# A change to a kernel

A Trainium2 kernel in raw Bass. Each change is traced through the code before it is run; then its result is given, and at the end why.

## The inputs

From the reference program:

~~~python
kernel_name = 'mk_gnn_ffn_d1_gnn_r8_b69f6c'
~~~

The reference program's inputs, by name, type and shape:

~~~text
x: float32 [6250, 256]
src: int32 [106250]
dst: int32 [106250]
edge_attr3_1x1: float32 [106250, 1, 1]
L0_gnn_W: float32 [256, 256]
L0_gnn_w_att_src: float32 [1, 4, 64]
L0_gnn_w_att_dst: float32 [1, 4, 64]
L0_ffn_Wr: float32 [256, 8]
L0_ffn_br: float32 [8]
L0_ffn_W1: float32 [8, 256, 256]
L0_ffn_b1: float32 [8, 256]
L0_ffn_g1: float32 [8, 256]
L0_ffn_be1: float32 [8, 256]
L0_ffn_m1: float32 [8, 256]
L0_ffn_v1: float32 [8, 256]
L0_ffn_W2: float32 [8, 256, 256]
L0_ffn_b2: float32 [8, 256]
L0_ffn_g2: float32 [8, 256]
L0_ffn_be2: float32 [8, 256]
L0_ffn_m2: float32 [8, 256]
L0_ffn_v2: float32 [8, 256]
L0_ffn_Wo: float32 [8, 256, 256]
L0_ffn_bo: float32 [8, 256]
~~~

## The kernel

This version passes the check below. Parts that the changes do not touch are left out, as marked.

~~~python
from contextlib import ExitStack
import concourse.bass as bass
from concourse import mybir
ALU = mybir.AluOpType
ACT = mybir.ActivationFunctionType
AX = mybir.AxisListType
F32 = mybir.dt.float32
I32 = mybir.dt.int32
U32 = mybir.dt.uint32
F32R = mybir.dt.float32r
BF16 = mybir.dt.bfloat16
P = 128
NT = 125
D = 256
KC = D // P
H = 4
# ... lines 17 to 19 left out
TE = 18
WIN = P * TE
TH = TE * H
EX = 8
# ... lines 24 to 34 left out
NATIVE = 3
ROWS_CUT = ((0, 112), (112, NT))
TS = TE + 1
CHUNKS = 4
TC = TE // 2
# ... lines 40 to 43 left out
class Pair:
# ... lines 45 to 47 left out
    def begins(self, d):
        return self.n < d
    def within(self, count):
        return self.n < count
    def tile(self, u):
        return self.n * 2 + u
# ... lines 54 to 64 left out
class Plan:
    def __init__(self, logits, sums, shift_dst, bounds, onehots, residuals, turn, runs=None, low=True):
        self.logits, self.sums, self.shift_dst, self.bounds, self.onehots = logits, sums, shift_dst, bounds, onehots
        self.residuals, self.turn, self.runs, self.low = residuals, turn, runs, low
    def messages(self, s):
        if self.low or self.runs is None:
            return self.sums.get(s + 1, ())
# ... lines 72 to 74 left out
STEADY = Plan(0, dict(SOON), 1, 3, {3: (0,), 4: (1,), 5: (2,), 6: (3,)}, {5: (0,), 6: (1,)}, 7)
PLANS = {0: Plan(0, dict(SOON), 1, 3, {3: (0,), 4: (1,), 5: (2,), 6: (3,)}, {5: (0,), 6: (1,)}, 6, low=False),
         1: Plan(3, {5: (0,), 6: (1, 2, 3)}, 4, 5, {6: (0,), 7: (1, 2, 3)}, {7: (0, 1)}, 8, runs=2, low=False),
         2: Plan(2, {4: (0, 1), 5: (2, 3)}, 3, 4, {5: (0, 1), 6: (2, 3)}, {5: (0,), 6: (1,)}, 7, runs=1, low=False)}
def plan_of(g):
    return PLANS.get(g.n, STEADY) if g is not None else STEADY
def late(g):
    return g is not None and plan_of(g).runs is not None
def before(f, s, steps):
    return (f, s - steps) if s >= steps else (f + -1, s - steps + EX)
class Chain:
    def __init__(self, eng, sem):
        self.eng, self.sem, self.base, self.count = eng, sem, 0, 0
    def start(self, base):
        self.base, self.count = base, 0
    def did(self, ins):
        ins.then_inc(self.sem, 1)
        self.count += 1
    def settle(self, alone=None):
        self.eng.wait_ge(self.sem, self.base + self.count)
        if alone is not None:
            self.eng.sem_inc(alone, 1)
def gnn_ffn_kernel(nc, x, src, dst, dist, W, att_src, att_dst, Wr, br, W1, b1, g1, be1, m1, v1, W2, b2, g2, be2,
# ... lines 98 to 100 left out
    TILES = N // NT
    NP = TILES // 2
    EB = E // NT
    assert NP * 2 * NT == N and EB * NT == E and TILES + 1 <= P and NP >= 4
    EPAD = (-(E + WIN)) % P
    PADDED = E + WIN + EPAD
    with ExitStack() as ctx:
        def sb(name, shape, dt=F32):
            return ctx.enter_context(nc.sbuf_tensor(name, shape, dt))
        def bank(name):
            return ctx.enter_context(nc.psum_tensor(name, [P, 512], F32))
        def sem(name):
            return ctx.enter_context(nc.semaphore(name))
        table = nc.dram_tensor("table", [N, ROW], F32, kind="Internal").ap()
        src_pad = nc.dram_tensor("src_pad", [PADDED], I32, kind="Internal").ap()
        dst_pad = nc.dram_tensor("dst_pad", [PADDED + P], I32, kind="Internal").ap()
# ... lines 117 to 119 left out
        iota = sb("iota", [P, NT])
        base_i = sb("base_i", [P, TILES], I32)
        base = sb("base", [P, TILES])
        node_i = sb("node_i", [P, TILES], I32)
        node = sb("node", [P, TILES])
        ids_i = sb("ids_i", [P, TILES], I32)
        bound_i = sb("bound_i", [P, 1], I32)
# ... lines 127 to 129 left out
        pad_fill = sb("pad_fill", [P, TE], I32)
        neg_fill = sb("neg_fill", [P, TE], I32)
# ... lines 132 to 145 left out
        plan_i = sb("plan_i", [1, P + 1], I32)
        gath = sb("gath", [P, SLOTS, TE, ROW])
        onehot = sb("onehot", [P, CHUNKS, TC, NT], F32R)
        msg_hi = sb("msg_hi", [P, TC, ROW], F32R)
        msg_lo = sb("msg_lo", [P, TC, ROW], F32R)
        onehot_t = sb("onehot_t", [P, 2, WIN], BF16)
        src_win = sb("src_win", [P, WINS, 2, TE], U32)
        dst_win = sb("dst_win", [P, WINS, 2, TE], I32)
        dist_win = sb("dist_win", [P, WINS, 2, TE])
        x_res = sb("x_res", [P, RING, 2, D])
        bounds = sb("bounds", [P, 2, 2, H])
# ... lines 157 to 162 left out
        row_max = sb("row_max", [SEG, 2 * P])
        ed = sb("ed", [P, SEG, TE])
        z = sb("z", [P, 2, SEG * TE])
        lz = z[:, 0, :].rearrange("p (s t) -> p s t", s=SEG)
        rden = sb("rden", [P, 2, H])
        stats = sb("stats", [P, 2, 6])
        mv = sb("mv", [P, 2, 2])
        std = sb("std", [P, 2])
        rstd = sb("rstd", [P, 2])
        t_mv = sb("t_mv", [P, NORMS, 2, 2])
        t_root = sb("t_root", [P, NORMS, 2])
        xn = sb("xn", [P, 2, D])
        x1 = sb("x1", [P, RING, 2, D])
        xT = sb("xT", [P, RING, KC, 2, NT])
        logit_r = sb("logit_r", [P, 2, EX])
        rsub = sb("rsub", [P, 2, EX])
        rexp = sb("rexp", [P, 2, EX])
        rmax = sb("rmax", [P, 2])
        rsum = sb("rsum", [P, 2])
        rinv = sb("rinv", [P, 2])
        gate = sb("gate", [P, RING, 2, EX])
        gate_t = sb("gate_t", [4 * EX, 2, NT], F32R)
# ... lines 185 to 190 stand in the diff
        bankE = [bank("bankE0"), bank("bankE1")]
        bankH1, bankH2, bankY = bank("bankH1"), bank("bankH2"), bank("bankY")
        attn_in, small_in, pads_src = sem("attn_in"), sem("small_in"), sem("pads_src")
        weights_in = sem("weights_in")
        consts = sem("consts")
        dve_step = sem("dve_step")
        fills = sem("fills")
        wx_ready, bn_turned, bn_sum, bn_root, bn_ready = (
            sem("wx_ready"), sem("bn_turned"), sem("bn_sum"), sem("bn_root"), sem("bn_ready"))
        t_x = [sem(f"t_x{i}") for i in range(len(X_GROUPS) - 1)]
        t_var, t_std, t_norm, t_turned, t_xT, t_ft, t_rows = (
            sem("t_var"), sem("t_std"), sem("t_norm"), sem("t_turned"), sem("t_xT"), sem("t_ft"), sem("t_rows"))
        t_kept = sem("t_kept")
        t_stored = [sem(f"t_stored{i}") for i in range(FT)]
        p_all, p_in, p_first, p_coarse, p_block, p_fetched, p_row, p_flag, p_ready = (
            sem("p_all"), sem("p_in"), sem("p_first"), sem("p_coarse"), sem("p_block"), sem("p_fetched"), sem("p_row"),
            sem("p_flag"), sem("p_ready"))
        setup_done = sem("setup_done")
        passed = sem("passed")
        win_in = [sem(f"win_in{i}") for i in range(WINS)]
        x_in = [sem("x_in0"), sem("x_in1")]
        dst_low_in = [sem("dst_low_in0"), sem("dst_low_in1")]
        win_first, low_first = sem("win_first"), sem("low_first")
        low_ready, low_stored = sem("low_ready"), sem("low_stored")
        rows_in = [sem(f"rows_in{i}") for i in range(SLOTS)]
        esrc_kept, rel_ready = sem("esrc_kept"), sem("rel_ready")
        bounds_turned, bounds_kept = sem("bounds_turned"), sem("bounds_kept")
        runs_ready, runs_turned, carry_ready, carry_back = (
            sem("runs_ready"), sem("runs_turned"), sem("carry_ready"), sem("carry_back"))
        onehot_ready, onehotT_ready, edge_done, ed_ready, parts_ready = (
            sem("onehot_ready"), sem("onehotT_ready"), sem("edge_done"), sem("ed_ready"), sem("parts_ready"))
        logit_ready, ex_ready, msg_ready, hi_ready, lo_ready, agg_done = (
            sem("logit_ready"), sem("ex_ready"), sem("msg_ready"), sem("hi_ready"), sem("lo_ready"), sem("agg_done"))
        var_ready, std_ready, xn_ready, xT_done, xT_ready = (
            sem("var_ready"), sem("std_ready"), sem("xn_ready"), sem("xT_done"), sem("xT_ready"))
        route_done, rsub_ready, rexp_ready, gate_ready, gateT_done, gateT_kept = (
            sem("route_done"), sem("rsub_ready"), sem("rexp_ready"), sem("gate_ready"), sem("gateT_done"),
            sem("gateT_kept"))
        bo_ready = sem("bo_ready")
        bias_done, bias_added = sem("bias_done"), sem("bias_added")
        h1_done, h1_kept, h2_done, h2_kept, y_done, y_added = (
            sem("h1_done"), sem("h1_kept"), sem("h2_done"), sem("h2_kept"), sem("y_done"), sem("y_added"))
        out_stored = [sem("out_stored0"), sem("out_stored1")]
        table2 = nc.dram_tensor("table2", [N, ROW], F32, kind="Internal").ap()
        CH = -(-E // P)
        gp_rows = gath[:, 0, 0, :]
        gp_acc = gath[:, 0, 1, :]
        gp_res = gath[:, 0, 2, :]
        gp_dst_row = gath[:, 1, 0, 0:P].bitcast(I32)
# ... lines 240 to 247 left out
        gp_dst = sb("gp_dst", [P, 1], I32)
# ... lines 249 to 268 left out
        low_i = ed[:].rearrange("p s t -> p (s t)")[:, 0:2 * TILES].bitcast(I32).rearrange("p (k a) -> p k a", k=2)
# ... lines 270 to 275 left out
        def area(size):
            nonlocal taken
            taken += size
            assert taken <= XALL
            return setup[:, taken - size:taken]
        ft_rows = area(FT * 2 * ROW).rearrange("p (r u c) -> p r u c", r=FT, u=2)
        dst_all, dst_prev, blk = (area(EB).bitcast(I32) for _ in range(3))
        scr = area(EB)
        dst_and, dst_bf = prep[:, 0:EB].bitcast(I32), prep[:, EB:EB + EB // 2].bitcast(BF16)
        iota_i = prep[:, 1280:1280 + NT].bitcast(I32)
# ... lines 286 to 291 left out
        bo_four, bo_low, bo_i = h1_flat[:, 0:D], h1_flat[:, D:2 * D], h1_flat[:, 2 * D:2 * D + 2].bitcast(I32)
        bo_high = onehot[:, 1, :, :].rearrange("p t n -> p (t n)")[0:4 * EX, 0:D]
        J = TILES + 1
        blk_i = sb("blk_i", [P, 1], I32)
# ... lines 296 to 312 left out
        def load_window(eng, g):
            for u in range(2):
                first = eng.value_load(plan_i[0:1, bass.ds(g.tile(u), 1)], min_val=0, max_val=E)
                for buf, dram, off in ((src_win, src_pad.bitcast(U32), 0), (dst_win, dst_pad, 1), (dist_win, dist_pad, 0)):
                    eng.dma_start(buf[:, g.win, u, :], dram[bass.ds(first + off, WIN)].rearrange("(p t) -> p t", t=TE)
                                  ).then_inc(win_first if g.begins(1) else win_in[g.win], 16)
        def window_here(eng, g):
            if g.begins(1):
# ... lines 321 to 323 left out
        def load_low(eng, a, u):
            first = eng.value_load(plan_i[0:1, bass.ds(a.tile(u), 1)], min_val=0, max_val=E)
            eng.dma_start(onehot_t[:, u, :], dst_low[bass.ds(first, WIN)].rearrange("(a t) -> a t", a=1).broadcast_to([P, WIN])
                          ).then_inc(low_first if a.begins(1) else dst_low_in[u], 16)
        @block.sync
        def _(sp):
# ... lines 330 to 346 left out
            def load_weights():
                for buf, dram in ((w1, W1), (w2, W2), (wo, Wo)):
                    for q in range(4):
                        sp.dma_start(buf[:, q * 4:q * 4 + 4, :], dram.rearrange("e (c k) n -> k (e c) n", k=P)[:, q * 4:q * 4 + 4, :]
                                     ).then_inc(weights_in, 16)
# ... lines 352 to 363 left out
                    sp.sem_inc(res_free, 1)
                sp.wait_ge(sum_free, TILES * CH + 1)
                sp.dma_start(table.rearrange("(a b) c -> a (b c)", a=NT), table2.rearrange("(a b) c -> a (b c)", a=NT)).then_inc(gp_tables, 16)
                sp.dma_start(src_pad[0:N].rearrange("(p j) -> p j", p=NT), ids_i[0:NT, :]).then_inc(gp_tables, 16)
                sp.dma_start(dst_pad[1:1 + N].rearrange("(p j) -> p j", p=NT), ids_i[0:NT, :]).then_inc(gp_tables, 16)
                sp.dma_start(dst_pad[1 + N:1 + N + WIN].rearrange("(a b) -> a b", a=P), neg_fill[:, 0:TE]).then_inc(gp_tables, 16)
                sp.dma_start(dist_pad[0:N].rearrange("(p j) -> p j", p=NT), ones[0:NT, 0:TILES]).then_inc(gp_tables, 16)
                sp.dma_start(dst_low[0:N].rearrange("(p j) -> p j", p=NT), ids_low[0:NT, :]).then_inc(gp_tables, 16)
                sp.dma_start(dst_low[N:N + WIN].rearrange("(a b) -> a b", a=P), pad_low[:, :]).then_inc(gp_tables, 16)
                sp.wait_ge(gp_tables, 16 * 7)
                sp.wait_ge(gp_plan, 1)
                sp.nop().then_inc(setup_done, 1)
            general(sp, path)
            def load_res(g):
                sp.dma_start(x_res[0:NT, g.par, :, :], x_pairs[g.n]).then_inc(x_in[g.par], 16)
            def load_dst_low(a, u):
                sp.wait_ge(edge_done, a.tile(u) - 1)
                load_low(sp, a, u)
            def store(f):
                sp.wait_ge(y_added, f.n * EX + EX)
                sp.dma_start(out_pairs[f.n], x1[0:NT, f.par, :, :]).then_inc(out_stored[f.par], 16)
            for n in range(1, WINS):
# ... lines 386 to 395 stand in the diff
                    load_window(sp, g + WINS)
                if f is not None and not f.begins(1):
                    store(f + -1)
                if a is not None and (a + 1).within(NP):
                    load_dst_low(a + 1, 0)
                if g is not None and (g + 2).within(NP):
                    sp.wait_ge(xn_ready, g.n * 2 + 2)
                    load_res(g + 2)
                if a is not None and (a + 1).within(NP):
                    load_dst_low(a + 1, 1)
            over_stages(NP, first, body)
            store(Pair(NP - 1))
            sp.wait_ge(out_stored[0], 16 * ((NP + 1) // 2))
            sp.wait_ge(out_stored[1], 16 * (NP // 2))
        @block.gpsimd
        def _(pool):
            pool.memset(ident[:], 1.0).then_inc(consts, 1)
            pool.memset(pad_fill[:], 0).then_inc(fills, 1)
            pool.memset(neg_fill[:], -1).then_inc(fills, 1)
            pool.memset(pad_low[:], 255.0).then_inc(fills, 1)
            pool.memset(ones[:], 1.0).then_inc(consts, 1)
            pool.memset(eps_ln[:], LN_EPS).then_inc(consts, 1)
            pool.wait_ge(consts, 3)
            pool.affine_select(out=ident[:], in_=ident[:], compare_op=ALU.is_equal, fill=0.0, base=0,
                               pattern=[[1, P]], channel_multiplier=-1).then_inc(consts, 1)
            pool.iota(iota_i[:], [[1, NT]], base=0, channel_multiplier=0).then_inc(consts, 1)
            pool.iota(base_i[:], [[NT, TILES]], base=0, channel_multiplier=0).then_inc(consts, 1)
            pool.iota(node_i[:], [[NT, TILES]], base=0, channel_multiplier=1).then_inc(consts, 1)
            pool.iota(ids_i[:], [[1, TILES]], base=0, channel_multiplier=TILES).then_inc(consts, 1)
            pool.iota(bound_i[:], [[1, 1]], base=0, channel_multiplier=NT).then_inc(consts, 1)
            pool.iota(bo_i, [[EX, 2]], base=0, channel_multiplier=1).then_inc(consts, 1)
# ... lines 427 to 430 left out
            for l, params in enumerate(((b1, g1, be1, m1, v1), (b2, g2, be2, m2, v2))):
                for i, prm in enumerate(params):
# ... lines 433 to 439 left out
            pool.dma_start(dist_pad[E:E + WIN].rearrange("(a b) -> a b", a=P).bitcast(I32), pad_fill[:, 0:TE]).then_inc(pads_src, 16)
# ... lines 441 to 457 left out
                        pool.sem_inc(passed, 1)
                        pool.indirect_dma_start(gp_rows, None, table, bass.IndirectOffsetOnAxis(gp_src[:, 0:1], 0)).then_inc(max_rows, 16)
                    pool.wait_ge(max_free, j * CH + CH + 1)
                    pool.sem_inc(passed, 1)
                    with pool.Fori(0, CH) as i:
                        pool.wait_ge(sum_free, j * CH + i + 1)
                        pool.dma_start(gp_src[:], src_pad[bass.ds(i * P, P)].rearrange("(p a) -> p a", a=1).bitcast(U32)).then_inc(sum_in, 16)
                        pool.dma_start(gp_dst[:], dst_pad[bass.ds(i * P + 1, P)].rearrange("(p a) -> p a", a=1)).then_inc(sum_in, 16)
                        pool.dma_start(gp_dist[:], dist_pad[bass.ds(i * P, P)].rearrange("(p a) -> p a", a=1)).then_inc(sum_in, 16)
                        pool.dma_start(gp_dst_row, dst_pad[bass.ds(i * P + 1, P)].rearrange("(a e) -> a e", a=1).broadcast_to([P, P])).then_inc(sum_in, 16)
                        pool.wait_ge(sum_in, i * 64 + 64)
                        pool.sem_inc(passed, 1)
                        pool.indirect_dma_start(gp_rows, None, table, bass.IndirectOffsetOnAxis(gp_src[:, 0:1], 0)).then_inc(sum_rows, 16)
                    pool.wait_ge(sum_free, j * CH + CH + 1)
                    pool.sem_inc(passed, 1)
                    pool.inc_swdge_sem([max_in, max_rows, sum_in, sum_rows], [32 * CH, 16 * CH, 64 * CH, 16 * CH], mode="sub")
                    pool.nop().then_inc(tile_go, 1)
                pool.wait_ge(setup_done, 1)
            general(pool, path)
            load_window(pool, Pair(0))
            pool.wait_ge(low_stored, 48)
            for u in range(2):
# ... lines 480 to 518 stand in the diff
            over_pairs(0, NP, gather)
        @block.tensor
        def _(pe):
            pe.wait_ge(consts, 10)
            t_bank = (bankE, [bankB, bankY])
            def turn_x(g):
                pe.wait_ge(t_norm, g.n * 2 + 2)
                if not g.begins(1):
                    pe.wait_ge(t_xT, g.n)
                for u in range(2):
                    for c in range(KC):
                        mm = pe.transpose(bankA[:, (u * KC + c) * NT:(u * KC + c + 1) * NT],
                                          xnt[0:NT, g.par, u, c * P:(c + 1) * P], ident[0:NT, 0:NT])
                mm.then_inc(t_turned, 1)
            def project(g):
                pe.wait_ge(t_xT, g.n + 1)
                if not g.begins(2):
                    pe.wait_ge(t_rows, (g.n - 1) * 2)
                for u in range(2):
                    for c in range(KC):
                        mm = pe.matmul(t_bank[g.par][u][0:NT, 0:ROWX], xT[:, g.par, c, u, :], wx[:, c, :],
                                       start=(c == 0), stop=(c == KC - 1))
# ... lines 541 to 562 left out
            def turn_bounds(f, a):
# ... lines 564 to 566 left out
                for k in range(2):
                    mm = pe.transpose((bankH1 if a.begins(1) else bankA)[0:SEG, k * P:(k + 1) * P], bounds[:, k, :, :].rearrange("p u h -> p (u h)"), ident[:, :])
# ... lines 569 to 573 left out
            def turn_carry(a):
                pe.wait_ge(carry_ready, a.n + 1)
# ... lines 576 to 578 left out
            def to_edges(a):
                if a.begins(1):
# ... lines 581 to 592 left out
            def aggregate(g, c):
                pe.wait_ge(onehot_ready, g.n * CHUNKS + c + 1)
                if c == 0 and not g.begins(1):
                    pe.wait_ge(bias_added, g.n)
                if g.begins(NATIVE):
                    pe.wait_ge(msg_ready, g.n * CHUNKS + c + 1)
                    u, cols = c // 2, (c % 2) * TC
                    for t in range(TC):
                        mm = pe.matmul(bankE[u][0:NT, 0:ROW], onehot[:, c, t, :].bitcast(F32), gath[:, g.slot(u), cols + t, :],
                                       start=(cols + t == 0), stop=(cols + t == TE - 1))
                    mm.then_inc(agg_done, 1)
                    return
                pe.wait_ge(lo_ready, (g.n - NATIVE) * CHUNKS + c + 1)
                u, cols = c // 2, (c % 2) * TC
                for t in range(TC):
                    pe.matmul(bankE[u][0:NT, 0:ROW], onehot[:, c, t, :], msg_hi[:, t, :], start=(cols + t == 0), stop=False)
                    mm = pe.matmul(bankE[u][0:NT, 0:ROW], onehot[:, c, t, :], msg_lo[:, t, :], start=False, stop=(cols + t == TE - 1))
                mm.then_inc(agg_done, 1)
            def turn_x1(g):
                pe.wait_ge(xn_ready, g.n * 2 + 2)
# ... lines 613 to 619 left out
            def route(g):
                pe.wait_ge(xT_ready, g.n + 1)
# ... lines 622 to 632 left out
            def out_bias(f):
                pe.wait_ge(gateT_kept, f.n + 1)
                if f.begins(1):
# ... lines 636 to 639 left out
            def layer(weights, e, operand, target, between):
                for hc in range(KC):
                    for c in range(KC):
# ... lines 643 to 645 left out
                        if hc * KC + c < KC * KC - 1:
                            between()
                return mm
            def layer1(f, e, between):
                if e or not f.begins(1):
                    pe.wait_ge(h1_kept, f.n * EX + e)
                if e == 0:
                    pe.wait_ge(xT_ready, f.n + 1)
                    if f.begins(1):
                        pe.wait_ge(weights_in, 16 * 12)
                layer(w1, e, lambda c: xT[:, f.par, c, :, :].rearrange("p u n -> p (u n)"), bankH1, between).then_inc(h1_done, 1)
            def layer2(f, e, between):
                pe.wait_ge(h1_kept, f.n * EX + e + 1)
                if e or not f.begins(1):
                    pe.wait_ge(h2_kept, f.n * EX + e)
                layer(w2, e, lambda c: h1[:, e % 2, c, :, :].rearrange("p u n -> p (u n)"), bankH2, between).then_inc(h2_done, 1)
            def layer3(f, e, between):
                pe.wait_ge(h2_kept, f.n * EX + e + 1)
                if e or not f.begins(1):
                    pe.wait_ge(y_added, f.n * EX + e)
                for u in range(2):
                    for c in range(KC):
                        mm = pe.matmul(bankY[0:NT, u * D:(u + 1) * D], h2[:, e % 2, c, u, :], wo[:, e * KC + c, :],
                                       start=(c == 0), stop=(c == KC - 1))
                        if u * KC + c < 2 * KC - 1:
                            between()
                mm.then_inc(y_done, 1)
            def nothing():
                pass
            def first(a):
                turn_bounds(None, a)
                for _ in to_edges(a):
                    pass
                ahead = to_edges(a + 1)
                for _ in range(TE):
                    next(ahead)
                turn_runs(a)
                turn_carry(a)
                for _ in ahead:
                    pass
# ... lines 686 to 691 stand in the diff
                        layer1(f, s, nothing)
                        if s == 0:
                            route(f)
                        if s == 2:
                            out_bias(f)
                    if late(g) and s == plan.logits:
# ... lines 698 to 713 stand in the diff
                        for c in plan.sums.get(s, ()):
                            aggregate(g, c)
                    if a is not None and not late(a) and s == 6:
                        turn_runs(a)
                    if a is not None and not late(a) and s == 7:
                        turn_carry(a)
            def path():
                with pe.Fori(0, TILES) as j:
                    pe.wait_ge(tile_go, j + 1)
                    pe.sem_inc(passed, 1)
                    with pe.Fori(0, CH) as i:
                        pe.wait_ge(max_rows, i * 16 + 16)
                        for h in range(H):
                            mm = pe.matmul(bankA[0:NT, h * P:(h + 1) * P], gp_rows[:, D + h:D + h + 1].broadcast_to([P, NT]),
                                           ident[:, :], start=True, stop=True)
                        mm.then_inc(max_spread, 1)
                    with pe.Fori(0, CH) as i:
                        pe.wait_ge(sum_masks, j * CH + i + 1)
                        pe.matmul(bankB[:, 0:2 * H], gp_onehot_t[0:NT, :], gp_edm[0:NT, :], start=True, stop=True).then_inc(sum_edge, 1)
                        pe.wait_ge(sum_msg, j * CH + i + 1)
                        pe.matmul(bankE[0][0:NT, 0:ROW], gp_onehot[:, :], gp_rows[:, :], start=True, stop=True).then_inc(sum_agg, 1)
            general(pe, path)
            over_stages(NP, first, body)
            last = Pair(NP - 1)
            layer2(last, EX - 1, nothing)
            layer3(last, EX - 2, nothing)
            layer3(last, EX - 1, nothing)
        @block.scalar
        def _(act):
# ... lines 743 to 750 left out
            def keep_xT(g):
                act.wait_ge(t_turned, g.n + 1)
                if not g.begins(2):
# ... lines 754 to 757 left out
            def keep_rows(g):
                act.wait_ge(t_ft, g.n * 2 + 2)
                if not g.begins(FT):
# ... lines 761 to 767 left out
            def turn(g):
                root(g)
                keep_xT(g + -2)
                if not g.begins(3):
# ... lines 772 to 780 left out
            def keep_esrc(a):
                if not a.begins(1):
                    act.wait_ge(logit_ready, a.n)
                for u in range(2):
                    act.wait_ge(rows_in[a.slot(u)], (a.tile(u) // SLOTS + 1) * PER_ROWS)
                    ins = act.activation(esrc[:, u * H:(u + 1) * H, 0:TE], gath[:, a.slot(u), :, D:ROW].rearrange("p t h -> p h t"), ACT.Copy)
                ins.then_inc(esrc_kept, 1)
            def keep_bounds(a):
                act.wait_ge(bounds_turned, a.n + 1)
                act.activation(bound_row[:].rearrange("r k e -> r (k e)"), (bankH1 if a.begins(1) else bankA)[0:SEG, 0:2 * P], ACT.Copy).then_inc(bounds_kept, 1)
            def keep_high(g, c):
                act.wait_ge(msg_ready, g.n * CHUNKS + c + 1)
                act.wait_ge(agg_done, g.n * CHUNKS + c)
                cols = (c % 2) * TC
                act.activation(msg_hi[:], gath[:, g.slot(c // 2), cols:cols + TC, :], ACT.Copy).then_inc(hi_ready, 1)
            def exp_logits(g):
                act.wait_ge(logit_ready, g.n + 1)
                for u in range(2):
                    ins = act.activation(gath[:, g.slot(u), :, D:ROW], lz[:, u * H:(u + 1) * H, :].rearrange("p h t -> p t h"), ACT.Exp)
                ins.then_inc(ex_ready, 1)
            def root1(g, u):
                act.wait_ge(var_ready, g.n * 2 + u + 1)
                act.activation(std[0:NT, u:u + 1], mv[0:NT, u, 1:2], ACT.Sqrt, bias=eps_ln[0:NT, :]).then_inc(std_ready, 1)
            def keep_x1T(g):
                act.wait_ge(xT_done, g.n + 1)
                act.activation(xT[:, g.par, :, :, :].rearrange("p c u n -> p (c u n)"), bankA[:, 0:2 * KC * NT], ACT.Copy).then_inc(xT_ready, 1)
            def exp_route(f):
                act.wait_ge(rsub_ready, f.n + 1)
                act.activation(rexp[0:NT, :, :], rsub[0:NT, :, :], ACT.Exp).then_inc(rexp_ready, 1)
# ... lines 810 to 812 left out
            def relu(f, e, l, done, target, source):
                act.wait_ge(done, f.n * EX + e + 1)
                kept = h1_kept if l == 0 else h2_kept
# ... lines 816 to 819 left out
                                         scale=bn_scale[:, l, e * KC + hc:e * KC + hc + 1])
                ins.then_inc(kept, 1)
            def relu1(f, e):
                if e >= 2 or not f.begins(1):
                    act.wait_ge(h2_done, f.n * EX + e - 1)
                relu(f, e, 0, h1_done, h1, bankH1)
            def relu2(f, e):
                if e >= 2 or not f.begins(1):
                    act.wait_ge(y_done, f.n * EX + e - 1)
                relu(f, e, 1, h2_done, h2, bankH2)
            def first(a):
                keep_bounds(a)
                keep_esrc(a)
            def body(f, g, a):
                plan = plan_of(g)
                for s in range(EX + 1):
                    run = f is not None and s < EX
                    if run:
                        relu1(f, s)
                    if g is not None and not late(g) and s == plan.logits:
                        exp_logits(g)
                    if run and s == 0:
# ... lines 842 to 857 stand in the diff
                        keep_esrc(g)
                    if late(g) and s == plan.logits:
                        exp_logits(g)
# ... lines 861 to 868 stand in the diff
                        act.wait_ge(sum_logit, j * CH + i + 1)
                        act.activation(gp_rows[:, D:ROW], gp_l, ACT.Exp).then_inc(sum_ex, 1)
            general(act, path)
            act.wait_ge(bn_ready, 1)
            over_stages(NP, first, body)
            relu2(Pair(NP - 1), EX - 1)
        @block.vector
        def _(dve):
            own = Chain(dve, dve_step)
            dve.wait_ge(consts, 10)
            own.did(dve.tensor_copy(iota[:], iota_i[:]))
            own.did(dve.tensor_copy(base[:], base_i[:]))
            own.did(dve.tensor_copy(node[:], node_i[:]))
            own.did(dve.tensor_copy(bound[:], bound_i[:]))
            own.did(dve.memset(logit[:], -BIG))
            own.did(dve.memset(reset[:], -BIG))
            own.did(dve.memset(row_reset[:], -BIG))
            own.did(dve.memset(row_max[:], -BIG))
            own.did(dve.tensor_scalar(low_i[:, 0, :], node_i[:], 255, None, ALU.bitwise_and))
            own.did(dve.tensor_scalar(low_i[:, 1, :], ids_i[:], 255, None, ALU.bitwise_and))
            own.settle()
            own.did(dve.tensor_copy(node_low[:], low_i[:, 0, :]))
            own.did(dve.tensor_copy(ids_low[:], low_i[:, 1, :]))
            def x_of(g, u):
                if g.begins(2):
                    return x_first[0:NT, g.par, u, :]
                return x_all[0:NT, bass.ds((g.n - 2) * 2 * D + u * D, D)]
            def moments(g):
                if not g.begins(1):
# ... lines 898 to 906 left out
            def norm(g):
# ... lines 908 to 910 left out
                if not g.begins(2):
# ... lines 912 to 1020 left out
            def path():
# ... lines 1022 to 1025 left out
                with dve.Fori(0, TILES) as j:
# ... lines 1027 to 1053 left out
                    with dve.Fori(0, CH) as i:
                        mine.start(tile_base + CH * MAX_STEPS + 3 + i * SUM_STEPS)
                        dve.wait_ge(sum_in, i * 64 + 64)
                        mine.did(dve.tensor_scalar(gp_rel[:], gp_dst[:], base[:, bass.ds(j, 1)], None, ALU.subtract))
                        mine.settle()
                        dve.tensor_scalar(gp_onehot[:], iota[:], gp_rel[:], None, ALU.is_equal)
# ... lines 1060 to 1072 left out
                        rows = gp_rows[:, 0:D].rearrange("e (h c) -> e h c", h=H)
                        dve.tensor_tensor(rows, rows, gp_w.unsqueeze(2).broadcast_to([P, H, DH]), ALU.mult).then_inc(sum_msg, 1)
# ... lines 1075 to 1090 left out
            def shift_dst(a):
                window_here(dve, a)
                here = rel[:, a.par, :, :]
                for u in range(2):
                    own.did(dve.tensor_scalar(here[:, u, :], dst_win[:, a.win, u, :], base[:, a.tile(u):a.tile(u) + 1], None, ALU.subtract))
# ... lines 1096 to 1098 left out
                dve.tensor_copy(bounds[:], here[:, :, 0:TE:TE - 1].rearrange("p u k -> p k u").unsqueeze(3).broadcast_to([P, 2, 2, H])
# ... lines 1100 to 1103 left out
            def row_bounds(a):
                dve.wait_ge(bounds_kept, a.n + 1)
                own.did(dve.tensor_tensor(row_reset[:, 1:2 * P - 1].rearrange("r (k e) -> r k e", k=2), bound_row[:, :, 1:P],
                                          bound_row[:, :, 0:P - 1], ALU.not_equal))
                own.did(dve.tensor_tensor(row_new[:], bound_row[:, 0, 1:P], bound_row[:, 1, 0:P - 1], ALU.not_equal))
                own.settle()
                own.did(dve.tensor_scalar(row_reset[:, 1:2 * P - 1], row_reset[:, 1:2 * P - 1], -BIG, None, ALU.mult))
                own.did(dve.tensor_scalar(row_new[:], row_new[:], -BIG, None, ALU.mult))
            def flat(buf):
                return buf.rearrange("p s t -> p (s t)")
            def runs(a):
                dve.wait_ge(esrc_kept, a.n + 1)
                own.settle()
                dve.tensor_tensor_scan(flat(prefix[:]), reset[:, 0:SEG * TS], flat(esrc), -BIG, ALU.add, ALU.max)
                dve.tensor_tensor_scan(flat(suffix[:])[:, ::-1], reset[:, 1:SEG * TS + 1][:, ::-1], flat(esrc)[:, ::-1], -BIG, ALU.add, ALU.max
                                       ).then_inc(runs_ready, 1)
            def carries(a):
# ... lines 1121 to 1126 left out
                dve.tensor_tensor_scan(row_max[:, P:2 * P][:, ::-1], row_reset[:, P:2 * P][:, ::-1], row_max[:, P:2 * P][:, ::-1], -BIG, ALU.add, ALU.max
                                       ).then_inc(carry_ready, 1)
# ... lines 1129 to 1132 left out
            def make_onehot(a, c):
                u, cols, order = c // 2, (c % 2) * TC, a.n * CHUNKS + c
                if order >= CHUNKS:
                    dve.wait_ge(agg_done, order + 1 - CHUNKS)
                dve.tensor_tensor(onehot[:, c, :, :], iota[:].unsqueeze(1).broadcast_to([P, TC, NT]),
                                  rel[:, a.par, u, cols:cols + TC].unsqueeze(2).broadcast_to([P, TC, NT]), ALU.is_equal).then_inc(onehot_ready, 1)
            def make_onehot_t(g, u):
                if g.begins(1):
# ... lines 1141 to 1145 left out
            def logits(g):
# ... lines 1147 to 1160 left out
                dve.tensor_tensor(lz[:].rearrange("p s t -> p (s t)"), z[:, 0, :], z[:, 1, :], ALU.subtract).then_inc(logit_ready, 1)
            def weigh(g):
                dve.wait_ge(ex_ready, g.n + 1)
# ... lines 1164 to 1167 left out
            def messages(g, c):
                u, cols = c // 2, (c % 2) * TC
                rows = gath[:, g.slot(u), cols:cols + TC, 0:D].rearrange("p t (h c) -> p t h c", h=H)
                dve.tensor_tensor(rows, rows, wgt[:, u * TE + cols:u * TE + cols + TC, :].unsqueeze(3).broadcast_to([P, TC, H, DH]),
                                  ALU.mult).then_inc(msg_ready, 1)
            def low_part(g, c):
                dve.wait_ge(hi_ready, (g.n - NATIVE) * CHUNKS + c + 1)
                whole = gath[:, g.slot(c // 2), (c % 2) * TC:(c % 2 + 1) * TC, :]
                dve.tensor_tensor(msg_lo[:], whole, msg_hi[:].bitcast(F32), ALU.subtract).then_inc(lo_ready, 1)
            def residual(g, u):
                dve.wait_ge(agg_done, g.n * CHUNKS + 2 * u + 2)
# ... lines 1179 to 1183 left out
                if not g.begins(2):
# ... lines 1185 to 1193 left out
                dve.bn_aggr(mv[0:NT, u, :], stats[0:NT, u, :]).then_inc(var_ready, 1)
            def norm1(g, u):
                dve.wait_ge(std_ready, g.n * 2 + u + 1)
                own.did(dve.reciprocal(rstd[0:NT, u:u + 1], std[0:NT, u:u + 1]))
                own.settle()
                dve.tensor_scalar(xn[0:NT, u, :], x1[0:NT, g.par, u, :], mv[0:NT, u, 0:1], rstd[0:NT, u:u + 1],
                                  ALU.subtract, ALU.mult).then_inc(xn_ready, 1)
# ... lines 1201 to 1210 left out
            def gates_sum(f):
                dve.wait_ge(rexp_ready, f.n + 1)
# ... lines 1213 to 1228 left out
            def add_y(f, e):
# ... lines 1230 to 1232 left out
                else:
                    dve.wait_ge(y_added, f.n * EX + e)
# ... lines 1235 to 1238 left out
                ins.then_inc(y_added, 1)
# ... lines 1240 to 1248 left out
            def first(a):
# ... lines 1250 to 1253 left out
                row_bounds(a)
                edge_sum(a)
                for c in range(CHUNKS):
# ... lines 1257 to 1259 left out
                runs(a)
                carries(a)
            def body(f, g, a):
                plan = plan_of(g)
                for s in range(EX + 1):
                    run = f is not None and s < EX
                    if late(g) and s == 0:
                        edge_sum(g)
                    if late(g) and s == plan.logits:
                        carries(g)
                    if g is not None and s == plan.logits:
                        logits(g)
                    if run and s == 0:
                        gates(f)
                    if run and a is not None and s in (0, 2):
                        make_onehot_t(a, s // 2)
                    if g is not None and not late(g) and s == plan.logits:
                        weigh(g)
                    if run and s == 0:
                        gates_sum(f)
                    if g is not None and plan.low:
                        for c in plan.sums.get(s, ()):
                            low_part(g, c)
                    if run and s == 2:
                        add_bias(f)
                    if g is not None:
                        for c in plan.messages(s):
                            messages(g, c)
                    if a is not None and s == plan.shift_dst:
                        shift_dst(a)
                    if g is not None:
# ... lines 1291 to 1297 stand in the diff
                            if u == 1:
                                residual(g, u)
                        if s == max(plan.residuals):
                            norm1(g, 0)
                            norm1(g, 1)
# ... lines 1303 to 1310 stand in the diff
                                residual(g, u)
# ... lines 1312 to 1327 stand in the diff
                        weigh(g)
            over_stages(NP, first, body)
            add_y(Pair(NP - 1), EX - 2)
            add_y(Pair(NP - 1), EX - 1)
INS = ["x", "src", "dst", "edge_attr3_1x1", "L0_gnn_W", "L0_gnn_w_att_src", "L0_gnn_w_att_dst", "L0_ffn_Wr", "L0_ffn_br",
       "L0_ffn_W1", "L0_ffn_b1", "L0_ffn_g1", "L0_ffn_be1", "L0_ffn_m1", "L0_ffn_v1", "L0_ffn_W2", "L0_ffn_b2",
       "L0_ffn_g2", "L0_ffn_be2", "L0_ffn_m2", "L0_ffn_v2", "L0_ffn_Wo", "L0_ffn_bo"]
def kernel(**inputs):
    import numpy as np
    import concourse.bacc as bacc
    from concourse.bass_utils import run_bass_kernel_spmd
    nc = bacc.Bacc("TRN2", target_bir_lowering=False, num_devices=1)
    arrays, args = {}, []
    for name in INS:
        a = np.ascontiguousarray(inputs[name])
        arrays[f"in_{name}"] = a
        args.append(nc.dram_tensor(f"in_{name}", a.shape, mybir.dt.from_np(a.dtype), kind="ExternalInput").ap())
    out = nc.dram_tensor("out", arrays["in_x"].shape, F32, kind="ExternalOutput").ap()
    gnn_ffn_kernel(nc, *args, out)
    return run_bass_kernel_spmd(nc, [arrays], core_ids=[0]).results[0]["out"]
~~~

## The check

Each version is built for the chip and then run in the instruction-level simulator with its race detector on. The run must end, and the outputs must be finite and agree with the reference within bounds. A version can fail by a data race, a semaphore race, a deadlock, NaN or inf, wrong values, a read of memory that it has not written, or a refusal by the build. The simulator fills memory that was never written with NaN and refuses most reads of bytes that still belong to an earlier tile.

## Change 1, to the kernel above

~~~diff
--- before.py
+++ after.py
@@ -185,6 +185,7 @@
         gate_parts = sb("gate_parts", [P, 2, 4, EX], F32R)
         h1 = sb("h1", [P, 2, KC, 2, NT])
         h2 = sb("h2", [P, 2, KC, 2, NT])
+        beat = sb("beat", [P, NT], I32)
         bankA, bankB, bankC = bank("bankA"), bank("bankB"), bank("bankC")
         wgt = bankC[:, 512 - 2 * TH:512].rearrange("p (t h) -> p t h", h=H)
         rel = bankC[:, 256:256 + RING * 2 * TE].rearrange("p (r u t) -> p r u t", r=RING, u=2)
@@ -386,10 +387,10 @@
                 load_window(sp, Pair(n))
             load_res(Pair(0))
             load_res(Pair(1))
-            load_weights()
             def first(a):
                 load_dst_low(a + 1, 0)
                 load_dst_low(a + 1, 1)
+                load_weights()
             def body(f, g, a):
                 if g is not None and (g + WINS).within(NP):
                     sp.wait_ge(msg_ready, g.n * CHUNKS + 1)
@@ -480,39 +481,20 @@
                 load_low(pool, Pair(0), u)
             for r in range(FT):
                 pool.wait_ge(t_stored[r], 32 * len(range(r, NP, FT)))
-            def released(events):
-                return [(sem, count) if r == 0 else None for sem, count, rows in events for r in range(rows)]
-            second = released((
-                (carry_ready, 1, 2), (logit_ready, 1, 2), (ex_ready, 1, 3), (msg_ready, 1, 2), (msg_ready, 2, 2), (msg_ready, 3, 2),
-                (onehot_ready, 5, 2), (msg_ready, 4, 2), (var_ready, 1, 3), (onehot_ready, 7, 2), (var_ready, 2, 2), (xn_ready, 2, 1),
-                (xT_ready, 1, 3), (rexp_ready, 1, 2), (h1_kept, 2, 2), (h2_kept, 1, 2), (h1_kept, 3, 2)))
-            third = released((
-                (esrc_kept, 2, 2), (carry_ready, 2, 2), (h1_kept, 5, 3), (logit_ready, 2, 2), (h1_kept, 6, 2), (msg_ready, 5, 2),
-                (h2_kept, 5, 1), (msg_ready, 6, 2), (msg_ready, 7, 2), (h1_kept, 7, 1), (msg_ready, 8, 2), (h2_kept, 6, 2),
-                (y_added, 5, 2), (agg_done, 6, 2), (agg_done, 7, 2), (agg_done, 8, 2), (var_ready, 4, 2), (h1_kept, 8, 2),
-                (xT_ready, 2, 1)))
-            fourth = released(tuple(
-                (sem, EX + s + d, rows) for s, counts in enumerate(((2, 1, 1), (2, 2, 1), (2, 1, 1), (2, 2, 1)))
-                for (sem, d), rows in zip(((h1_kept, 1), (h2_kept, 0), (y_added, -1)), counts)) + (
-                (h1_kept, 13, 2), (h2_kept, 12, 2), (y_added, 11, 2), (agg_done, 9, 2), (agg_done, 10, 2),
-                (h1_kept, 14, 2), (h2_kept, 13, 2), (y_added, 12, 2), (agg_done, 11, 2)))
-            early = {0: {}, 1: dict(enumerate(second)), 2: dict(enumerate(third)), 3: dict(enumerate(fourth))}
-            assert len(second) == len(third) == len(fourth) == 2 * TE
-            def pace(g, row):
-                if g.n in early:
-                    event = early[g.n].get(row)
-                    if event is not None:
-                        pool.wait_ge(*event)
-                    return
+            def rest():
+                pool.iota(beat[:], [[1, NT]], base=0, channel_multiplier=0)
             def gather(g):
                 window_here(pool, g)
                 for u in range(2):
-                    if 2 <= g.n < 2 + NATIVE:
-                        pool.wait_ge(agg_done, (g.n - 2) * CHUNKS + 2 * u + 2)
-                    elif g.n >= 2 + NATIVE:
-                        pool.wait_ge(lo_ready, (g.n - 2 - NATIVE) * CHUNKS + 2 * u + 2)
                     for t in range(TE):
-                        pace(g, u * TE + t)
+                        if t % TC == 0:
+                            c = 2 * u + t // TC
+                            if 2 <= g.n < 2 + NATIVE:
+                                pool.wait_ge(agg_done, (g.n - 2) * CHUNKS + c + 1)
+                            elif g.n >= 2 + NATIVE:
+                                pool.wait_ge(lo_ready, (g.n - 2 - NATIVE) * CHUNKS + c + 1)
+                        if not g.begins(1):
+                            rest()
                         pool.indirect_dma_start(gath[:, g.slot(u), t, :], None, table,
                                                 bass.IndirectOffsetOnAxis(src_win[:, g.win, u, t:t + 1], 0)
                                                 ).then_inc(rows_in[g.slot(u)], 16)
@@ -686,6 +668,9 @@
             def body(f, g, a):
                 small = to_edges(a) if f is not None and a is not None else iter(())
                 plan = plan_of(g)
+                def between():
+                    for _ in range(2):
+                        next(small, None)
                 for s in range(EX + 1):
                     run = f is not None and s < EX
                     if run:
@@ -698,16 +683,17 @@
                         turn_carry(g)
                     if a is not None and s == plan.bounds:
                         turn_bounds(f, a)
-                        for _ in small:
-                            pass
                     if run and (s >= 1 or not f.begins(1)):
-                        layer2(*before(f, s, 1), nothing)
+                        layer2(*before(f, s, 1), between if 1 <= s <= 6 else nothing)
                     if run and s == 1:
                         turn_gate(f)
                     if g is not None and s == plan.turn:
                         turn_x1(g)
                     if run and (s >= 2 or not f.begins(1)):
                         layer3(*before(f, s, 2), nothing)
+                    if s == 6:
+                        for _ in small:
+                            pass
                     if late(g) and s == plan.runs:
                         turn_runs(g)
                     if g is not None:
@@ -842,16 +828,15 @@
                         exp_route(f)
                     if a is not None and s == plan.bounds:
                         keep_bounds(a)
+                    if a is not None and not late(a) and s == 6:
+                        keep_esrc(a)
                     if g is not None and s == max(plan.residuals):
                         root1(g, 0)
-                        if f is None:
-                            root1(g, 1)
+                        root1(g, 1)
                     if g is not None and s == plan.turn:
                         keep_x1T(g)
                     if run and (s >= 1 or not f.begins(1)):
                         relu2(*before(f, s, 1))
-                    if f is not None and g is not None and s == max(plan.residuals):
-                        root1(g, 1)
                     if run and s == 1:
                         keep_gate(f)
                     if late(g) and s == plan.runs:
@@ -861,8 +846,6 @@
                     if g is not None and plan.low:
                         for c in plan.sums.get(s + 1, ()):
                             keep_high(g, c)
-                    if a is not None and not late(a) and s == (5 if f is not None else 6):
-                        keep_esrc(a)
             def path():
                 with act.Fori(0, TILES) as j:
                     with act.Fori(0, CH) as i:
@@ -1291,7 +1274,7 @@
                         for u in plan.residuals.get(s, ()):
                             if u == 0:
                                 residual(g, u)
-                    if a is not None and late(g) and s == plan.bounds + 2:
+                    if a is not None and s == plan.bounds + 2:
                         row_bounds(a)
                     if a is not None and late(g):
                         for u in plan.residuals.get(s, ()):
@@ -1303,8 +1286,6 @@
                     if a is not None:
                         for c in plan.onehots.get(s, ()):
                             make_onehot(a, c)
-                    if a is not None and not late(a) and s == 6:
-                        runs(a)
                     if not late(g) and g is not None:
                         for u in plan.residuals.get(s, ()):
                             if u == 1:
@@ -1312,16 +1293,16 @@
                         if f is None and s == max(plan.residuals):
                             norm1(g, 0)
                             norm1(g, 1)
+                    if a is not None and not late(a) and s == 6:
+                        runs(a)
+                    if f is not None and g is not None and not late(g) and s == max(plan.residuals):
+                        norm1(g, 0)
+                        norm1(g, 1)
                     if a is not None and not late(a) and s == 7:
                         edge_sum(a)
                         carries(a)
                     if run and (s >= 2 or not f.begins(1)):
                         add_y(*before(f, s, 2))
-                    if f is not None and g is not None and not late(g) and s == max(plan.residuals):
-                        norm1(g, 0)
-                        norm1(g, 1)
-                    if a is not None and not late(g) and s == plan.bounds:
-                        row_bounds(a)
                     if late(g) and s == plan.runs:
                         runs(g)
                     if late(g) and s == plan.logits:
~~~

### Trace

1. Hunks in order:
- `beat` is a new SBUF tensor [P, NT] I32, 500 bytes per partition.
- SP moves `load_weights()` from before `first` to the end of `first(a)` (`weights_in`, w1, w2, wo).
- Pool loses `released`, `early` and `pace`. It gains `rest()`, an iota into `beat`, and slot waits per chunk rather than per tile.
- PE gains `between`. `small` is spread over layer2 at s 1..6 and drained at s==6.
- ACT moves `keep_esrc(a)` to s==6 and joins `root1(g,1)` to `root1(g,0)`, ahead of relu2.
- DVE runs `row_bounds` at bounds+2 for every plan. `runs(a)` goes behind the second residual, and steady `norm1` goes before `add_y`.

2. `beat`. The only access is `pool.iota(beat[:], [[1, NT]], ...)`. The kernel's own `iota_i` uses the same pattern and dtype, and no PSUM is involved. Is a read of it missing an order? Nothing reads it. Back-to-back iotas overwrite it with no wait between them. The Trainium skill's GPSIMD page says cores may drift apart between Pool instructions, but each core serves its own 16 partitions. So every byte of `beat` is always rewritten by the same core with the same value, and the page's hazard needs a read across cores. Whether the detector objects to a same-engine rewrite is not shown. The SBUF total cannot be formed from the printed lines; the growth is 500 bytes.

3. Weights. SP `first(Pair(0))` first runs load_dst_low(Pair 1, 0), which waits edge_done >= 1, then u=1, which waits edge_done >= 2. Could PE need weights before giving those? PE `first` runs `to_edges(a)` for pair 0 with no weights. The first reader is layer1 with f=Pair 0, e=0, behind `pe.wait_ge(weights_in, 16 * 12)`. Three tensors times four DMAs is 12, so that line closes it. The 12 DMAs are issued later than before, so an alias with set-up memory is met no sooner.

4. Gather reuse. A pair has 2 tiles and 4 chunks of TC = 9 columns. Trip g=2, u=0: t=0 gives c=0 and waits agg_done >= 1; t=9 gives c=1 and waits 2. For u=1 the values are 3 and 4. These release pair 0, the previous user of those slots. Native aggregate c reads `gath[:, g.slot(u), cols + t, :]` for exactly the columns cols..cols+8, so the wait matches the bytes. At g=4 the values are 9..12, for pair 2.
At g=5 pair 3 is the first non-native pair: lo_ready >= 1..4. `low_part` reads the same chunk and waits hi_ready, so keep_high's read is finished too; PE then reads msg_hi and msg_lo, not gath. exp_logits writes all columns, but before weigh and messages, hence before the first agg_done or lo_ready of that pair. Middle trip g=10 waits (10-5)*4+c+1 = 21..24, which is pair 8's chunks. The last pair follows the same formula. Finer waits cover each write.

5. Removed paces. Pair 0 has an empty dict. Pair 1 (slots 2 and 3, taking four slots) is now ungated after pair 0, where it had begun with carry_ready >= 1. Did those events protect bytes? The names printed as slices of `gath` are `gp_rows`, `gp_acc`, `gp_res` in slot 0 and `gp_dst_row` in slot 1. Pool passes all t_stored first, and setup_done too where it runs `path`. Any alias of slots 2 or 3 would be in lines left out. Pairs 2 and 3 keep slot waits. From pair 4 on `pace` did nothing. rows_in cannot run ahead: a later tile in the slot starts only after its previous tenant was consumed.

6. PE interleave. `layer` calls `between` for hc*KC+c < 3, three times, with two nexts each: 6 per s. Six stages give 36, or 2*TE; the s==6 drain takes any rest. The matmuls fall inside bankH2's accumulation; if they target another bank, first_mm there clears nothing in bankH2. The target is in left-out lines. PE `first` already splits to_edges(a+1) around turn_runs and turn_carry, which shows that interleaving those two is tolerated.
Can PE starve? At s=1 the first item needs onehot_t u=0, made by DVE at s=0 after `gates(f)`, whose route is issued by PE at s=0. Item 19, at s=4, needs u=1, made by DVE at s=2. DVE s=1 ends with add_y(f-1,7), fed by layer3(f-1,7), which PE issues at s=1 after that s=1 layer2 call. The u=1 need comes three stages later. No cycle.
SP's load_dst_low(a+1, ...) waits edge_done 2a+1 and 2a+2, both met by s=6, and its consumer is the next body.
With f None, small is empty; edges of pair 1 come from `first`.

7. ACT s=6, steady. keep_esrc(a) waits rows_in for a; Pool needs only chunks of a-2 = f, finished in the previous body, and logit_ready a.n from s=0. Then root1(g,1) waits var_ready 2g+2 before relu2(f,5) is issued. Does residual(g,1) need relu2(f,5)? It needs agg_done 4g+4. DVE's add_y(f,4) at s=6 stands behind residual, and layer3(f,5) at PE s=7 waits y_added 8f+5, so chunk 3 must be aggregated by PE s=6. PE s=6 needs h1_kept 8f+6 (relu1(f,5)) and h2_kept 8f+5 (relu2(f,4)), both ACT s=5. keep_high for it runs at the end of ACT s=4. The suspected ring stays open.
Late plan 1, s=7: residual(1,1) needs the sums at s=6 and row_bounds(2), whose keep_bounds was at s=5. add_y(0,4) needs relu2(0,4), ACT s=5. Also free.

8. DVE. row_bounds at 5 in the steady plan and plan 0, 7 in plan 1, 6 in plan 2. Is it still ahead of carries(a)? Steady carries is at s=7; pairs 1 and 2 use it in the next body. Does it overwrite row_reset still needed by carries(g)? Plan 1 runs carries(g) at s=3, plan 2 at s=2, steady in the previous body.
bankA: turn_x1 at 6, 7 or 8 overwrites what keep_bounds reads, and it waits xn_ready 2g+2. norm1 follows row_bounds in every plan (plan 2: the row_bounds line precedes the late residuals), and row_bounds waits bounds_kept. So that transitive order survives. bound_row's next writer comes after the next shift_dst, which follows the settled reads.
runs(a) at s=6 waits esrc_kept, given before ACT's roots; norm1 then waits std_ready, which needs only residuals ahead of it. PE turn_runs(a) is after the s=6 aggregates. xn is free, since keep_x1T(g-1) preceded root1(g). Each move stays within one body, so own's counts per body are unchanged.

9. Weighing. No certain fault. The riskiest new access is Pool's early write into the first chunk of a slot while the second chunk is still in use, closed by `pool.wait_ge(lo_ready, (g.n - 2 - NATIVE) * CHUNKS + c + 1)`. Remaining risks, by order: left-out PSUM targets of to_edges, hidden aliases of gath slots 2 and 3, and the unwaited `beat` rewrites. The forecast is a pass.

Verdict before the run: it passes the check (chance of passing: 75 in 100).

### Result

The version failed with a data race.

~~~text
RaceCondition: Single-core race (core 0)
WRITE(beat) without proper synchronization with prior op WRITE(beat) which is Pool instruction #89, but this WRITE is only synchronized with Pool instructions through #18.
Prior Instruction I-2149 :  PL Iota wait:S[win_in1]>=96 out=[dt.int32@beat_set:[[125, 128], [1, 125]]] pattern=[[1, 125]] base=0 channel_multiplier=0 
Current Instruction I-2153 :  PL Iota out=[dt.int32@beat_set:[[125, 128], [1, 125]]] pattern=[[1, 125]] base=0 channel_multiplier=0 
~~~

## Trying a fix

Both sides of the race are Pool writes of `beat`. I-2149 carries `S[win_in1]>=96`: two tiles, three loads, 16 each, the wait of `window_here` for pair 1. So it is the `rest()` of row 0, and I-2153 the one of the next row. The later write is ordered only behind Pool instructions through #18, not behind #89. Step 2 names the rewrite but treats equal bytes from the same core as harmless; the check asks for a completed write first. The added `pool.iota(beat[:], ...)` in `rest()` gives no semaphore, so none of the 36 rests of a pair is ordered behind its forerunner. One repair is a completion count and a Pool wait on it. Placed in `rest()`, it covers every row and every pair; the other printed lines never touch `beat`.

~~~diff
--- before.py
+++ after.py
@@ -208,4 +208,5 @@
             sem("p_flag"), sem("p_ready"))
         setup_done = sem("setup_done")
+        beat_done = sem("beat_done")
         passed = sem("passed")
         win_in = [sem(f"win_in{i}") for i in range(WINS)]
@@ -482,6 +483,7 @@
             for r in range(FT):
                 pool.wait_ge(t_stored[r], 32 * len(range(r, NP, FT)))
-            def rest():
-                pool.iota(beat[:], [[1, NT]], base=0, channel_multiplier=0)
+            def rest(g, row):
+                pool.iota(beat[:], [[1, NT]], base=0, channel_multiplier=0).then_inc(beat_done, 1)
+                pool.wait_ge(beat_done, (g.n - 1) * 2 * TE + row + 1)
             def gather(g):
                 window_here(pool, g)
@@ -495,5 +497,5 @@
                                 pool.wait_ge(lo_ready, (g.n - 2 - NATIVE) * CHUNKS + c + 1)
                         if not g.begins(1):
-                            rest()
+                            rest(g, u * TE + t)
                         pool.indirect_dma_start(gath[:, g.slot(u), t, :], None, table,
                                                 bass.IndirectOffsetOnAxis(src_win[:, g.win, u, t:t + 1], 0)
~~~

Pair 1 row 0 gives count 1 and waits for 1; its last row gives 36, and pair 2 row 0 waits for 37. Each wait therefore equals the number of iotas issued, so it can be met, and the next write follows the last completed one. One more semaphore is used; the total is not fully printed, but the printed names leave room under the 256 on the core, of which some are reserved. The larger risk is a second fault in the moved edge matmuls, whose PSUM targets are left out. Chance of passing: 80 in 100.

The patched version passed the check.

The run confirms that ordering each iota behind the last clears the race. The wait also holds each row fetch behind its iota, which is more order than the two writes of `beat` need. No printed line reads `beat` and both writes store the same values, so the wait mends no wrong value; it gives the order that the check asks for. The patched version was not run on a chip. "treats equal bytes from the same core as harmless" is too strong: step 2 left the detector open. Calling I-2149 pair 1's row 0 is only likely, since `window_here` is partly left out.

## Why change 1 failed

The deciding rule comes from the message and from the patch that passed: a Pool write must be synchronized with the completion of the earlier Pool write to the same bytes, even on one Pool queue. Here a semaphore does this. Issue order does not count. Before the change nothing here needed such an order: `beat` did not exist, and `pace` only waited.

A chip would not be harmed. Both iotas start at the same partition, so the same Q7 core writes the same bytes; the GPSIMD page's hazard is between different cores. The values are also identical, and no printed line reads `beat`.

The trace in hindsight. Step 2 reached the exact pair, "Back-to-back iotas overwrite it with no wait between them", and reasoned correctly that one core rewrites its own bytes. It then left "Whether the detector objects to a same-engine rewrite is not shown" unanswered. Step 9 wrote "No certain fault", which is false under this check, and ranked the rewrites last. That judged the chip, while the check is the race detector.

Printed code gave a hint. `pool.memset(ident[:], 1.0)` and the `affine_select` on `ident` are both Pool work on the same partitions, and `pool.wait_ge(consts, 3)` stands between them. The `affine_select` also reads `ident`, so this pair alone does not settle the case of a bare rewrite. DVE likewise uses `own.settle()` before its dependent steps.

Step 5 also says that a later tile in a slot "starts only after its previous tenant was consumed". That is false for the new waits: from pair 2 on, the later tile may start once the first chunk of the tenant is consumed. The `rows_in` wait for the tenant in `keep_esrc` still comes before that.

Steps 5 and 7 also rest on lines that are not printed. Step 7 placed chunk 3's `keep_high` at the end of ACT s=4, though `SOON` is left out. Step 5 gave pair 1 slots 2 and 3 on a stated assumption, "taking four slots"; the value of `SLOTS` is not printed. None of these points bears on this failure, and the patched version does not change those lines.

To carry over. When a change adds a repeated Pool write to one scratch buffer, look for a completion increment and a wait between successive writes, even if nothing reads the buffer: this race detector does not accept queue order for two Pool writes to the same bytes.
